# A change to a kernel

A Trainium2 kernel in raw Bass. Each change is traced through the code before it is run; then its result is given, and at the end why.

## The reference

~~~python
import numpy as np
import jax
import jax.numpy as jnp
def _softmax(x, axis=-1):
    return jax.nn.softmax(x, axis=axis)
def _gelu(x):
    return jax.nn.gelu(x, approximate=True)
def _silu(x):
    return jax.nn.silu(x)
def _sigmoid(x):
    return jax.nn.sigmoid(x)
def _layernorm(x, axis=-1, eps=1e-05):
    m = jnp.mean(x, axis=axis, keepdims=True)
    v = jnp.var(x, axis=axis, keepdims=True)
    return (x - m) / jnp.sqrt(v + eps)
def _scatter_add(tgt, idx, src, axis=0):
    return tgt.at[idx].add(src)
def _segment_sum(src, seg, n):
    return jax.ops.segment_sum(src, seg, n)
kernel_name = 'mk_adaln_d1_jaxref_r8_b5e2ff'
def setup_inputs(seed: int=0):
    np.random.seed(seed)
    _w = jnp.asarray
    def _L0_attn_setup():
        import jax, jax.numpy as jnp
        import numpy as np
        N_HEADS = 16
        PALACE_PERIOD = 8
        def _palace_mask(T, inter_palace_weight):
            idx = jnp.arange(T) % PALACE_PERIOD
            intra = idx[:, None] == idx[None, :]
            w = jax.nn.sigmoid(inter_palace_weight)
            return jnp.where(intra, jnp.float32(1.0), w)
        key = jax.random.key(seed)
        B, T, D = (2, 256, 128)
        x = jax.random.normal(key, (B, T, D), dtype=jnp.float32)
        inter_palace_weight = jnp.array(0.1, dtype=jnp.float32)
        return {'x': x, 'inter_palace_weight': inter_palace_weight}
    _L0_attn_in = _L0_attn_setup()
    def _L0_ffn_setup():
        import jax, jax.numpy as jnp
        import numpy as np
        HIDDEN = 128
        NUM_EXPERTS = 16
        TOP_K = 6
        EPS = 1e-10
        key = jax.random.key(seed)
        k1, k2, k3, k4 = jax.random.split(key, 4)
        tokens = jax.random.normal(k1, (4, 256, HIDDEN), dtype=jnp.float32)
        bound = 1.0 / np.sqrt(HIDDEN)
        router_w = jax.random.uniform(k2, (NUM_EXPERTS, HIDDEN), jnp.float32, -bound, bound)
        router_b = jax.random.uniform(k3, (NUM_EXPERTS,), jnp.float32, -bound, bound)
        expert_w = jax.random.normal(k4, (NUM_EXPERTS, HIDDEN, HIDDEN), dtype=jnp.float32) / np.sqrt(HIDDEN)
        return {'tokens': tokens, 'router_w': router_w, 'router_b': router_b, 'expert_w': expert_w}
    _L0_ffn_in = _L0_ffn_setup()
    _L0_c = _w((lambda *s: np.random.randn(*s).astype(np.float32) * 0.05)(8, 128))
    _L0_wmod = _w((lambda *s: np.random.randn(*s).astype(np.float32) * 0.05)(128, 6 * 128) * 128 ** (-0.5))
    _d = {'L0_attn_x': _L0_attn_in['x'], 'L0_attn_inter_palace_weight': _L0_attn_in['inter_palace_weight'], 'L0_ffn_router_w': _L0_ffn_in['router_w'], 'L0_ffn_router_b': _L0_ffn_in['router_b'], 'L0_ffn_expert_w': _L0_ffn_in['expert_w'], 'L0_c': _L0_c, 'L0_wmod': _L0_wmod}
    _x0 = _d['L0_attn_x']
    _d['L0_attn_x'] = jax.random.normal(jax.random.fold_in(jax.random.key(seed), 1), (8, 512, 128), dtype=_x0.dtype)
    del _x0
    return _d
def reference(L0_attn_x, L0_attn_inter_palace_weight, L0_ffn_router_w, L0_ffn_router_b, L0_ffn_expert_w, L0_c, L0_wmod):
    def _L0_attn_ref(x, inter_palace_weight):
        import jax, jax.numpy as jnp
        import numpy as np
        N_HEADS = 16
        PALACE_PERIOD = 8
        def _palace_mask(T, inter_palace_weight):
            idx = jnp.arange(T) % PALACE_PERIOD
            intra = idx[:, None] == idx[None, :]
            w = jax.nn.sigmoid(inter_palace_weight)
            return jnp.where(intra, jnp.float32(1.0), w)
        B, T, D = x.shape
        H = N_HEADS
        hd = D // H
        scale = hd ** (-0.5)
        q = x.reshape(B, T, H, hd).transpose(0, 2, 1, 3)
        scores = jnp.einsum('bhqd,bhkd->bhqk', q, q) * scale
        m = _palace_mask(T, inter_palace_weight)
        attn = jax.nn.softmax(scores * m, axis=-1)
        out = jnp.einsum('bhqk,bhkd->bhqd', attn, q)
        return out.transpose(0, 2, 1, 3).reshape(B, T, D)
    def _L0_ffn_ref(tokens, router_w, router_b, expert_w):
        import jax, jax.numpy as jnp
        import numpy as np
        HIDDEN = 128
        NUM_EXPERTS = 16
        TOP_K = 6
        EPS = 1e-10
        B, S, H = tokens.shape
        E = expert_w.shape[0]
        T = B * S
        logits = jnp.einsum('bsh,eh->bse', tokens, router_w) + router_b
        probs = jax.nn.softmax(logits, axis=-1)
        top_p, top_i = jax.lax.top_k(probs, TOP_K)
        top_p = top_p / (jnp.sum(top_p, axis=-1, keepdims=True) + EPS)
        x = tokens.reshape(T, H)
        flat_i = top_i.reshape(T, TOP_K)
        flat_p = top_p.reshape(T, TOP_K)
        gate = jnp.zeros((T, E), dtype=flat_p.dtype)
        gate = gate.at[jnp.arange(T)[:, None], flat_i].add(flat_p)
        acc = jnp.maximum(jnp.sum(gate, axis=-1), EPS)
        out = jnp.zeros_like(x)
        for e in range(E):
            out = out + x @ expert_w[e] * gate[:, e:e + 1]
        out = (out / acc[:, None]).reshape(B, S, H)
        out = out + EPS * jnp.sum(top_p, axis=-1, keepdims=True)
        return out
    x = L0_attn_x
    mod = (_silu(L0_c) @ L0_wmod).reshape(L0_c.shape[0], 6, 1, -1)
    sa, ca, ga, sb, cb, gb = (mod[:, 0], mod[:, 1], mod[:, 2], mod[:, 3], mod[:, 4], mod[:, 5])
    ga = (2 * (ga >= 0) - 1) * jnp.maximum(jnp.abs(ga), 0.25)
    gb = (2 * (gb >= 0) - 1) * jnp.maximum(jnp.abs(gb), 0.25)
    h = _layernorm(x, axis=-1) * (1 + ca) + sa
    x = x + ga * _L0_attn_ref(h, L0_attn_inter_palace_weight)
    h = _layernorm(x, axis=-1) * (1 + cb) + sb
    x = x + gb * _L0_ffn_ref(h, L0_ffn_router_w, L0_ffn_router_b, L0_ffn_expert_w)
    return x
_drawn_inputs = setup_inputs
def setup_inputs(seed=0):
    import zlib
    import numpy as np
    out = dict(_drawn_inputs(seed))
    spreads = {}
    factors = {'L0_ffn_router_b': 3.039}
    for name, (base, spread) in spreads.items():
        noise = np.random.default_rng([zlib.crc32(name.encode()), seed]).standard_normal(out[name].shape)
        drawn = base * np.exp(spread * noise) if base else spread * noise
        out[name] = jnp.asarray(drawn.astype(out[name].dtype))
    for name, factor in factors.items():
        out[name] = (out[name] * factor).astype(out[name].dtype)
    return out
~~~

## The kernel

This version passes the check below. Parts that the changes do not touch are left out, as marked.

~~~python
from contextlib import ExitStack
import numpy as np
import concourse.bass as bass
from concourse import mybir
F32 = mybir.dt.float32
BF16 = mybir.dt.bfloat16
I32 = mybir.dt.int32
ALU = mybir.AluOpType
ACT = mybir.ActivationFunctionType
AX_X = mybir.AxisListType.X
P = 128
HEADS, HD = 16, 8
RES = 8
HG = 4
TOPK = 6
LN_EPS, FFN_EPS = 1e-5, 1e-10
# ... lines 17 to 21 left out
def adaln_block(nc, x, ipw, router_w, router_b, expert_w, c, wmod, out):
    B, T, D = x.shape
    E = expert_w.shape[0]
    NT = T // P
    NG = HEADS // HG
    UNITS = HG * NT // 2
    BU = NG * UNITS
    RB = T // RES
    CE = 4
    CPT = E // CE
    CHUNKS = NT * CPT
    assert D == P and T == 512 and NT == 4 and HEADS * HD == D
# ... lines 34 to 43 stand in the diff
        return on, sum(drain_on_vec(*c) == on for c in upto)
    assert HEAD_N + sum(TAIL.values()) == CHUNKS
    def tokens(t, b, half):
        return t[b].rearrange("(j i two) d -> two j i d", i=NT, two=2)[half]
    keys_scr = nc.dram_tensor("keys_scr", (B, HEADS, len(SLOTS), HD, T), BF16, kind="Internal").ap()
    qry_scr = nc.dram_tensor("qry_scr", (B, 2, HEADS, 3, HD, T), BF16, kind="Internal").ap()
    guard_scr = nc.dram_tensor("guard_scr", (B, HEADS, 3, T), BF16, kind="Internal").ap()
    ctx = ExitStack()
    with ctx:
        def sb(name, shape, dt=F32):
            return ctx.enter_context(nc.sbuf_tensor(name, shape, dt))
        def sem(name):
            return ctx.enter_context(nc.semaphore(name))
        xt = sb("xt", [P, B, NT, D])
# ... lines 58 to 62 left out
        c_in = sb("c_in", [B, D])
        rw_in = sb("rw_in", [E, D])
        wmod_sb = sb("wmod_sb", [D, 6 * D])
        cT = sb("cT", [D, B])
        c_exp = sb("c_exp", [D, B])
        siluT = sb("siluT", [D, B])
        rwT = sb("rwT", [D, E])
        rb = sb("rb", [P, E])
        we = sb("we", [D, E, D])
        modT = sb("modT", [D, 6, B])
        gates = sb("gates", [D, 3, B])
        gate_tmp = sb("gate_tmp", [D, 2, B])
        gate_rows = sb("gate_rows", [P, 3, B, D])
# ... lines 76 to 84 left out
        xs = sb("xs", [P, NT, D])
        h3 = sb("h3", [D, 3, T])
        hres = sb("hres", [D, 3, T])
        parts = sb("parts", [D, 3, 3, T], BF16)
        sq = sb("sq", [D, T])
        g_neg = sb("g_neg", [HEADS, T])
        g_res = sb("g_res", [HEADS, T])
        g_parts = sb("g_parts", [HEADS, 3, T], BF16)
        h_one = sb("h_one", [D, T])
        blk = sb("blk", [P, 2, RES])
        rowmax = sb("rowmax", [P, NT, HEADS])
        keys = sb("keys", [P, 2, HG, T], BF16)
        qry_w = sb("qry_w", [P, 2, HG, T], BF16)
        qry_c = sb("qry_c", [P, 2, HG, T], BF16)
        vals = sb("vals", [P, NT, HEADS, VW])
        probs = sb("probs", [P, 2, HG, NT, T])
        o_sb = sb("o_sb", [P, T])
        rden = sb("rden", [P, NT, HG])
        att = sb("att", [P, NT, HG, HD])
        att_step = sb("att_step", [P, NT, HG * HD])
        xs2 = sb("xs2", [P, NT, D])
# ... lines 106 to 112 stand in the diff
        pz = sb("pz", [P, 6, NT])
        prb = sb("prb", [P, NT, E + 2])
        top8 = sb("top8", [P, NT, 8])
# ... lines 116 to 123 stand in the diff
        ps = ctx.enter_context(nc.psum_tensor("ps", [P, 8, T], F32))
        SUMS, TURN, EXPERT = 4, 5, 6
        consts_in = sem("consts_in")
        small_in = sem("small_in")
        rb_in = sem("rb_in")
# ... lines 129 to 171 left out
        added = sem("added")
# ... lines 173 to 177 left out
        expd = sem("expd")
        summed = sem("summed")
        sums_out = sem("sums_out")
# ... lines 181 to 191 left out
        expert = sem("expert")
        expert_used = sem("expert_used")
        y_done = sem("y_done")
        pool_fin = sem("pool_fin")
        drain_vec = sem("drain_vec")
        drain_act = sem("drain_act")
        last_pair = sem("last_pair")
        last_y = sem("last_y")
        last_chain = sem("last_chain")
        y_out = sem("y_out")
        def after(eng, s, n):
            if not (isinstance(n, int) and n <= 0):
                eng.wait_ge(s, n)
        def apart(eng, s, n):
            after(eng, s, n)
            if not isinstance(n, int):
                eng.nop(nofuse=True)
        class Chain:
# ... lines 210 to 213 left out
            def link(self, ins, alone=False):
                self.k += 1
                ins.then_inc(self.s, 1)
                (apart if alone else after)(self.eng, self.s, self.n * self.per + self.k)
# ... lines 218 to 234 left out
        tail_chunks = chunk_list(TAIL, HEAD_N)
        STORES = 16 * (len(SLOTS) + 2 * 3)
        def units(hh, spread):
            if spread:
                return [(2 * (hh % 2) + j, hh // 2) for j in range(2)]
# ... lines 240 to 250 stand in the diff
        def newton(eng, chain, n, nrt, seeded_s, done):
            eng.wait_ge(seeded_s, n + 1)
            chain.start(eng, n)
            y, u = nrt[:, 2, :], nrt[:, 3, :]
            for k in range(3):
                chain.link(eng.tensor_tensor(u, y, y, ALU.mult))
                chain.link(eng.tensor_tensor(u, u, nrt[:, 1, :], ALU.mult), alone=True)
                chain.link(eng.tensor_scalar(u, u, 1.5, None, ALU.add))
                ins = eng.tensor_tensor(y, y, u, ALU.mult)
# ... lines 260 to 265 left out
        def _(sp):
            def load_x(b, done):
                for half in range(2):
                    sp.dma_start(xt[half * RB:half * RB + RB, b, :, :], tokens(x, b, half)).then_inc(done, 16)
            load_x(0, x0_in)
            sp.dma_start(wmod_sb[:, :], wmod).then_inc(consts_in, 16)
            def store(b):
                for part, done in enumerate((hi_done, mid_done, split_done)):
                    apart(sp, done, 3 * b + 1)
                    for slot, (kp, _) in enumerate(SLOTS):
                        if kp == part:
                            sp.dma_start(keys_scr[b, :, slot], parts[:, 0, kp, :]).then_inc(stored, 16)
# ... lines 278 to 283 left out
            def load(b, t):
                slot, h0 = t % 2, HG * t
                done = loaded[slot]
                k = keys_scr[b, h0:h0 + HG].rearrange("h s d n -> (s d) h n")
                sp.dma_start(keys[0:ROWS, slot, :, :], k).then_inc(done, 16)
                for v, dst in ((0, qry_w), (1, qry_c)):
                    row = 0
                    for n in (3, 2, 1):
                        q = qry_scr[b, v, h0:h0 + HG, 0:n].rearrange("h a d n -> (a d) h n")
                        sp.dma_start(dst[row:row + n * HD, slot, :, :], q).then_inc(done, 16)
                        row += n * HD
            def load_guard(b, t):
                slot, h0 = t % 2, HG * t
                g = guard_scr[b, h0:h0 + HG].rearrange("h a n -> a h n")
                sp.dma_start(qry_w[ROWS:ROWS + 3, slot, :, :], g).then_inc(loaded[slot], 16)
            def put_out(b):
                apart(sp, y_done, b + 1)
                for half in range(2):
                    sp.dma_start(tokens(out, b, half), xt[half * RB:half * RB + RB, b, :, :]).then_inc(y_out, 16)
# ... lines 303 to 331 left out
            sp.dma_start(rb[:, :], bass.AP(router_b.tensor, 0, [[0, P], [1, E]])).then_inc(rb_in, 16)
            sp.dma_start(we[:, :, :], expert_w.rearrange("e d n -> d e n")).then_inc(we_in, 16)
# ... lines 334 to 337 left out
            for i in range(NT):
                sp.wait_ge(last_y, i + 1)
                for half in range(2):
                    sp.dma_start(tokens(out, B - 1, half)[:, i], xt[half * RB:half * RB + RB, B - 1, i, :]).then_inc(
# ... lines 342 to 344 left out
        def _(pool):
# ... lines 346 to 361 left out
            def squares(n):
                pool.wait_ge(hT_done, n + 1)
                after(pool, guard_psum, n)
                pool.tensor_tensor(sq[:, :], h3[:, 0, :], h3[:, 0, :], ALU.mult).then_inc(sq_done, 1)
# ... lines 366 to 370 left out
            def add(n, q):
                i, cc = divmod(q, CPT)
                if cc:
                    k = n * NT * (CPT - 1) + i * (CPT - 1) + cc - 1
                    pool.wait_ge(expert_used, n * CHUNKS + q + 1)
                    after(pool, added, k)
                    pool.tensor_tensor(acc[:, i], acc[:, i], gated[:, (i * (CPT - 1) + cc - 1) % 2],
                                       ALU.add).then_inc(added, 1)
            def body(b, tail, head, prep):
                for s in range(16):
                    if s == 0 and not (isinstance(b, int) and b == 0):
                        put_vals(b, NG - 2)
                    if s == 1 and prep:
                        newton(pool, nwt, b + 1, nr, seeded, rstd_done)
                    if s == 4:
                        put_vals(b, NG - 1)
# ... lines 387 to 396 left out
                    if tail:
                        for q in tail_chunks[s]:
                            add(b - 2, q)
                    if head:
                        for q in (head_chunks if prep else last_head_chunks)[s]:
                            add(b - 1, q)
            def base(n):
                apart(pool, xs_done, n + 1)
                pool.tensor_tensor(xt[:, n], xt[:, n], rows(1, n), ALU.add).then_inc(based, 1)
# ... lines 406 to 410 left out
            squares(0)
            pool.wait_ge(zeroed, 2)
            put(pool.memset(vals[:, :, :, HD:HD + 1], 1.0))
            for t in range(NG - 1):
                put_vals(0, t)
# ... lines 416 to 451 stand in the diff
            act.dma_start(rw_in[:, :], router_w).then_inc(small_in, 16)
            act.dma_start(wcol[:, 0:1], bass.AP(ipw.tensor, 0, [[0, P], [1, 1]])).then_inc(small_in, 16)
            act.wait_ge(small_in, 48)
            act.activation(wcol[:, 1:2], wcol[:, 0:1], ACT.Exp, scale=-1.0).then_inc(act_set, 1)
            act.wait_ge(dve_set, 1)
            act.activation(c_exp[:, :], cT[:, :], ACT.Exp, scale=-1.0).then_inc(act_set, 1)
            def h_out(n):
                act.wait_ge(hT_turned, n + 1)
                after(act, split_done, 3 * n)
                after(act, sq_done, n)
                after(act, guard_psum, n)
                act.activation(h3[:, 0, :], ps[:, TURN, :], ACT.Identity, bias=modT[:, 0, bass.ds(n, 1)],
                               scale=modT[:, 1, bass.ds(n, 1)]).then_inc(hT_done, 1)
            def first_parts(n):
                after(act, stored, n * STORES)
# ... lines 467 to 473 left out
            def guard_first(n):
                act.wait_ge(guard_read, n + 1)
                after(act, guard_stored, 16 * n)
# ... lines 477 to 480 left out
            def gate_row(n):
                k, half = divmod(n, 2)
                act.wait_ge(rows_done, n + 1)
                src = ps[:, EXPERT + n % 2, :].rearrange("p (b d) -> p b d", d=D)
# ... lines 485 to 492 stand in the diff
                act.activation(pex[:, :, :], lgt[:, :, :], ACT.Exp).then_inc(pex_done, 1)
            def sums_copy(g):
                act.wait_ge(summed, g + 1)
                after(act, sums_turned, g)
                act.activation(o_sb[:, :], ps[:, SUMS, :], ACT.Copy).then_inc(sums_out, 1)
            def exps(b, t, hh, spread):
                if hh == 0:
                    after(act, summed, b * NG + t - 1)
                for j, (head, p) in enumerate(units(hh, spread)):
                    u = t * UNITS + 2 * hh + j
                    act.wait_ge(scored, b * BU + u + 1)
                    bank = 2 * j
                    act.activation(probs[:, t % 2, head, 2 * p:2 * p + 2, :], ps[:, bank:bank + 2, :],
                                   ACT.Exp, scale=SCALE).then_inc(expd, 1)
            def body(b, tail, head, prep):
                for s in range(16):
                    t, hh = divmod(s, HG)
                    first = isinstance(b, int) and b * NG + t < 2
                    if hh == 0 and not first:
                        sums_copy(b * NG + t - 2)
                    exps(b, t, hh, t == NG - 1 and not prep)
# ... lines 514 to 533 left out
            for n in range(6):
                gate_row(n)
            schedule(act, body)
            def gate_chunk(dst, n, q):
                i, cc = divmod(q, CPT)
# ... lines 539 to 557 stand in the diff
            act.wait_ge(y_done, B - 2)
# ... lines 559 to 567 stand in the diff
                if n == B - 1:
                    drain_chunk(n, q)
        @block.vector
        def _(dve):
            n_setup = [0]
            def link(ins):
                n_setup[0] += 1
                ins.then_inc(dve_chain, 1)
                dve.wait_ge(dve_chain, n_setup[0])
            prep_c, res_c, gate_c, fin_c = Chain(prep_chain), Chain(res_chain), Chain(gate_chain), Chain(fin_chain, per=3)
            def moments(chain, src, stats, mv, nrt, seeded_s):
# ... lines 579 to 584 left out
                chain.link(dve.tensor_scalar(nrt[:, 0, :], mv[:, :, 1], LN_EPS, None, ALU.add))
                dve.tensor_scalar(nrt[:, 1, :], nrt[:, 0, :], -0.5, None, ALU.mult)
                chain.link(dve.tensor_scalar(nrt[:, 4, :].bitcast(I32), nrt[:, 0, :].bitcast(I32), 1, None,
                                             ALU.arith_shift_right))
                dve.tensor_scalar(nrt[:, 2, :].bitcast(I32), nrt[:, 4, :].bitcast(I32), -1.0,
                                  float(0x5F3759DF), ALU.mult, ALU.add).then_inc(seeded_s, 1)
            def normalise(dst, src, mv, nrt, done):
                for i in range(NT):
                    ins = dve.tensor_scalar(dst[:, i, :], src[:, i, :], mv[:, i, 0:1], nrt[:, 2, i:i + 1],
                                            ALU.subtract, ALU.mult)
                ins.then_inc(done, 1)
            def prep_ln(n):
                prep_c.start(dve, n)
                moments(prep_c, xt[:, n], stats, mv, nr, seeded)
            def prep_xs(n):
                dve.wait_ge(rstd_done, n + 1)
                after(dve, vals_done, n * NG)
                after(dve, hT_turned, n)
                prep_c.end()
                normalise(xs, xt[:, n], mv, nr, xs_done)
            def scale_h(n):
                dve.wait_ge(hT_done, n + 1)
                for k in range(2):
                    dve.tensor_scalar(h3[:, 1 + k, :], h3[:, 0, :], wcol[:, 2 + k:3 + k], None,
                                      ALU.mult).then_inc(scaled_done, 1)
# ... lines 610 to 619 left out
            def true_max(n):
                with dve.Fori(0, HEADS) as h:
                    dve.tensor_scalar(h_one[:, :], h3[:, 0, :], head_sel[:, bass.ds(h, 1)], None,
                                      ALU.mult).then_inc(one_done, 1)
                    for i in range(NT):
# ... lines 625 to 629 left out
                        dve.tensor_tensor(blk[:, 1, :], blk[:, 0, :], mask_w[:, i, :],
                                          ALU.mult).then_inc(one_used, 1)
# ... lines 632 to 636 left out
            def guard_out(n):
                dve.wait_ge(guard_psum, n + 1)
                dve.tensor_scalar(g_neg[:, :], ps[0:HEADS, TURN, :], -1.0, None, ALU.mult).then_inc(guard_read, 1)
# ... lines 640 to 646 left out
            def finish_group(b, t):
# ... lines 648 to 652 left out
                dve.tensor_tensor(att[:, :, :, :], src[:, :, :, 0:HD],
                                  rden[:, :, :].unsqueeze(3).to_broadcast([P, NT, HG, HD]),
                                  ALU.mult).then_inc(att_done, 1)
                dve.wait_ge(att_done, g + 1)
                dve.tensor_tensor(att_step[:, :, :], att[:, :, :, :].rearrange("p i h d -> p i (h d)"),
                                  rows(0, b)[:, :, cols], ALU.mult).then_inc(den_chain, 1)
                dve.wait_ge(den_chain, 2 * g + 2)
                apart(dve, based, b + 1)
                dve.tensor_tensor(xt[:, b, :, cols], xt[:, b, :, cols], att_step[:, :, :],
                                  ALU.add).then_inc(x2_done, 1)
            def second_moments(n):
                apart(dve, x2_done, (n + 1) * NG)
                res_c.start(dve, n)
                moments(res_c, xt[:, n], stats2, mv2, nr2, seeded2)
            def second_ln(n):
                dve.wait_ge(rstd2_done, n + 1)
                after(dve, h2_turned, n)
                normalise(xs2, xt[:, n], mv2, nr2, xs2_done)
                res_c.end()
            def wide(t_, n_=E):
                return t_.unsqueeze(2).to_broadcast([P, NT, n_])
            def router(n):
                dve.wait_ge(logits, n + 1)
                gate_c.start(dve, n)
                lp = ps[:, TURN, 0:NT * E].rearrange("p (i e) -> p i e", e=E)
                dve.tensor_tensor(lgt[:, :, :], lp, rb[:, :].unsqueeze(1).to_broadcast([P, NT, E]),
                                  ALU.add).then_inc(logits_read, 1)
                dve.wait_ge(logits_read, n + 1)
                gate_c.link(dve.tensor_reduce(lmx[:, :], lgt[:, :, :], AX_X, ALU.max))
                dve.tensor_tensor(lgt[:, :, :], lgt[:, :, :], wide(lmx[:, :]), ALU.subtract).then_inc(lgt_done, 1)
            def router_gates(n):
                dve.wait_ge(pex_done, n + 1)
                gate_c.link(dve.tensor_reduce(pz[:, 0, :], pex[:, :, :], AX_X, ALU.add))
                gate_c.link(dve.reciprocal(pz[:, 1, :], pz[:, 0, :]))
                gate_c.link(dve.tensor_tensor(prb[:, :, 0:E], pex[:, :, :], wide(pz[:, 1, :]), ALU.mult), alone=True)
                for i in range(NT):
                    ins = dve.max(top8[:, i, :], prb[:, i, 0:E])
                gate_c.link(ins)
                gate_c.link(dve.tensor_copy(top8[:, :, TOPK:8], prb[:, :, E:E + 2]), alone=True)
                for i in range(NT):
                    ins = dve.match_replace(rest[:, i, :], top8[:, i, :], prb[:, i, :], 0.0)
                gate_c.link(ins)
                gate_c.link(dve.tensor_tensor(gsel[:, :, :], prb[:, :, 0:E], rest[:, :, 0:E], ALU.subtract))
                gate_c.link(dve.tensor_reduce(pz[:, 2, :], gsel[:, :, :], AX_X, ALU.add))
                gate_c.link(dve.tensor_scalar(pz[:, 2, :], pz[:, 2, :], FFN_EPS, None, ALU.add))
# ... lines 698 to 709 stand in the diff
                k = i * (CPT - 1) + cc - 1
                dve.wait_ge(expert, n * CHUNKS + q + 1)
                if cc:
# ... lines 713 to 726 stand in the diff
                fin_c.link(dve.tensor_tensor(ffn_step[:, :, :], ffn_row[:, :, :], rows(2, n), ALU.mult))
                dve.tensor_tensor(xt[:, n], xt[:, n], ffn_step[:, :, :], ALU.add).then_inc(y_done, 1)
                dve.wait_ge(y_done, n + 1)
                fin_c.end()
            dve.memset(own[:, :, :], 0.0).then_inc(dve_chain, 1)
            dve.memset(prb[:, :, E:E + 1], -1.0).then_inc(dve_chain, 1)
            dve.memset(prb[:, :, E + 1:E + 2], -2.0).then_inc(dve_chain, 1)
# ... lines 734 to 744 left out
            dve.tensor_copy(cT[:, :], ps[:, TURN, 0:B]).then_inc(dve_set, 1)
            link(dve.tensor_copy(rwT[:, :], ps[:, TURN, B:B + E]))
            dve.wait_ge(act_set, 2)
            link(dve.tensor_scalar(c_exp[:, :], c_exp[:, :], 1.0, None, ALU.add))
            link(dve.reciprocal(c_exp[:, :], c_exp[:, :]))
            dve.tensor_tensor(siluT[:, :], cT[:, :], c_exp[:, :], ALU.mult).then_inc(dve_set, 1)
            link(dve.tensor_scalar(wcol[:, 1:2], wcol[:, 1:2], 1.0, None, ALU.add))
            link(dve.reciprocal(wcol[:, 2:3], wcol[:, 1:2]))
            link(dve.tensor_scalar(wcol[:, 3:4], wcol[:, 2:3], -1.0, 1.0, ALU.mult, ALU.add))
            prep_xs(0)
            dve.tensor_scalar(mask_w[:, :, :], own[:, :, :], wcol[:, 3:4], wcol[:, 2:3], ALU.mult,
                              ALU.add).then_inc(dve_set, 1)
            dve.wait_ge(pe_set, 2)
            link(dve.tensor_copy(modT[:, :, :], ps[:, EXPERT, 0:6 * B].rearrange("p (k b) -> p k b", b=B)))
            dve.tensor_scalar(modT[:, 4, :], modT[:, 4, :], 1.0, None, ALU.add).then_inc(dve_chain, 1)
            dve.tensor_scalar(modT[:, 1, :], modT[:, 1, :], 1.0, None, ALU.add).then_inc(dve_chain, 1)
# ... lines 761 to 786 left out
            for k, col in ((0, 2), (1, 5)):
                dst = gates[:, 2 * k, :]
# ... lines 789 to 795 left out
            for n in range(6):
                k, half = divmod(n, 2)
                after(dve, rows_done, n - 1)
                dve.tensor_tensor(acc[:, n % 2, :, :], ident[:, :].unsqueeze(1).to_broadcast([P, 4, P]),
                                  gates[:, k, 4 * half:4 * half + 4].unsqueeze(2).to_broadcast([P, 4, P]),
                                  ALU.mult).then_inc(diag_set, 1)
# ... lines 802 to 804 left out
            def body(b, tail, head, prep):
                for s in range(16):
# ... lines 807 to 822 left out
                    if s == 9 and head:
                        second_ln(b - 1)
# ... lines 825 to 843 left out
                            experts(b - 1, q)
                    if s == 15 and isinstance(b, int) and b == 0:
                        dve.wait_ge(x_in, 32 * (B - 2))
                        dve.wait_ge(rb_in, 16)
            schedule(dve, body)
# ... lines 849 to 882 stand in the diff
                n_last[0] += 1
                ins.then_inc(last_chain, 1)
                dve.wait_ge(last_chain, n_last[0])
            def finish_tile(i):
                if i < NT - 1:
                    dve.wait_ge(last_pair, 2 * i + 2)
                else:
                    wait_drained(dve, B - 1, CHUNKS - 2)
# ... lines 891 to 904 stand in the diff
                    drain_chunk(B - 1, CPT - 1)
                else:
                    finish_tile(i - 1)
            drain_chunk(B - 1, CHUNKS - 1)
            finish_tile(NT - 1)
        @block.tensor
        def _(pe):
            mm = pe.matmul
            def turn4(src, done):
                for i in range(NT):
                    ins = pe.transpose(ps[:, TURN, i * P:(i + 1) * P], src(i), ident[:, :])
# ... lines 916 to 919 left out
            def prep_guard(n):
                with pe.If(unsafe_v):
                    with pe.Fori(0, HEADS) as h:
                        pe.wait_ge(one_done, n * HEADS + h + 1)
                        for i in range(NT):
# ... lines 925 to 927 left out
                            mm(ps[:, EXPERT + 1, :], h_one[:, i * P:(i + 1) * P], h3[:, 0, :], start=True,
                               stop=True).then_inc(one_score, 1)
                    pe.wait_ge(rowmax_done, n + 1)
                    for i in range(NT):
                        ins = pe.transpose(ps[0:HEADS, TURN, i * P:(i + 1) * P], rowmax[:, i, :], ident[:, :])
                    ins.then_inc(guard_psum, 1)
                with pe.Else():
                    pe.wait_ge(sq_done, n + 1)
                    mm(ps[0:HEADS, TURN, :], head_sel[:, :], sq[:, :], start=True,
                       stop=True).then_inc(guard_psum, 1)
            def scores(b, t, hh, spread):
                if hh == 0:
                    pe.wait_ge(loaded[t % 2], (b * 2 + t // 2 + 1) * 8 * 16)
                for j, (head, p) in enumerate(units(hh, spread)):
                    u = t * UNITS + 2 * hh + j
                    after(pe, expd, b * BU + u - 1)
                    for k in range(2):
                        bank, i = 2 * j + k, 2 * p + k
                        lo, sl = i * P, t % 2
                        mm(ps[:, bank, :], keys[:, sl, head, lo:lo + P], qry_w[:, sl, head, :], start=True, stop=False,
                           skip_group_check=True)
                        for r in range(2):
                            at = lo + r * RB
                            ins = mm(ps[r * RB:(r + 1) * RB, bank, at:at + RB], keys[:, sl, head, at:at + RB],
                                     qry_c[:, sl, head, at:at + RB], start=False, stop=True, skip_group_check=True)
                    ins.then_inc(scored, 1)
            def sums(g, t, i, spread=False):
                if i == 0:
                    pe.wait_ge(vals_done, g + 1)
                    pe.wait_ge(expd, (g + 1) * UNITS - (UNITS // 2 if spread else 0))
                    after(pe, sums_out, g)
                if i == NT // 2 and spread:
                    pe.wait_ge(expd, (g + 1) * UNITS)
                for hh in range(HG):
                    ins = mm(ps[VW * hh:VW * hh + VW, SUMS, :], vals[:, i, HG * t + hh, :],
                             probs[:, t % 2, hh, i, :], start=(i == 0), stop=(i == NT - 1), skip_group_check=True)
                if i == NT - 1:
                    ins.then_inc(summed, 1)
            def sums_turn(g):
                pe.wait_ge(sums_out, g + 1)
                turn4(lambda i: o_sb[:, i * P:(i + 1) * P], sums_turned)
            def h2_turn(n):
                pe.wait_ge(xs2_done, n + 1)
                turn4(lambda i: xs2[:, i, :], h2_turned)
# ... lines 972 to 983 stand in the diff
            pe.transpose(ps[:, TURN, 0:B], c_in[:, :], ident[0:B, 0:B])
            pe.transpose(ps[:, TURN, B:B + E], rw_in[:, :], ident[0:E, 0:E]).then_inc(pe_set, 1)
            pe.wait_ge(consts_in, 16)
            pe.wait_ge(dve_set, 2)
            for k in range(6):
                ins = mm(ps[:, EXPERT, k * B:(k + 1) * B], wmod_sb[:, k * D:(k + 1) * D], siluT[:, :],
# ... lines 990 to 993 left out
            for k in range(2):
                ins = pe.transpose(ps[0:1, EXPERT + 1, k * P:(k + 1) * P], bound[:, k:k + 1], ident[:, :])
# ... lines 996 to 1001 left out
            for n in range(6):
                pe.wait_ge(diag_set, n + 1)
                after(pe, act_set, 2 + n - 1)
                mm(ps[:, EXPERT + n % 2, :], ones[:, :], acc[:, n % 2, :, :], start=True,
# ... lines 1006 to 1008 left out
            def body(b, tail, head, prep):
                for s in range(16):
                    t, hh = divmod(s, HG)
                    g = b * NG + t
                    scores(b, t, hh, t == NG - 1 and not prep)
                    if not (isinstance(b, int) and g < 1):
                        sums(g - 1, (t - 1) % NG, hh)
                    if hh == 1 and not (isinstance(b, int) and g < 2):
                        if t < 2:
                            after(pe, att_done, g - 2)
                        elif t == 2:
                            pe.wait_ge(guard_read, b + 2) if prep else pe.wait_ge(att_done, b * NG)
                        elif head:
# ... lines 1022 to 1025 left out
                    if s == 6 and prep:
                        after(pe, att_done, b * NG)
# ... lines 1028 to 1031 left out
                    if s == 10 and head:
                        pe.wait_ge(att_done, b * NG + 1)
# ... lines 1034 to 1042 left out
                    if s == 15 and isinstance(b, int) and b == 0:
                        pe.wait_ge(act_set, 8)
                        pe.wait_ge(we_in, 16)
            schedule(pe, body)
            last = B * NG - 1
# ... lines 1048 to 1063 stand in the diff
            sums(last, NG - 1, 1, spread=True)
            pe.wait_ge(att_done, last - 1)
            sums_turn(last - 1)
            sums(last, NG - 1, 2, spread=True)
            sums(last, NG - 1, 3, spread=True)
# ... lines 1069 to 1082 stand in the diff
        "L0_c", "L0_wmod"]
def kernel(**inputs):
    import concourse.bacc as _bacc
    from concourse.bass_utils import run_bass_kernel_spmd as _run
    nc = _bacc.Bacc("TRN2", target_bir_lowering=False, num_devices=1)
# ... lines 1088 to 1098 left out
~~~

## The check

Each version is built for the chip and then run in the instruction-level simulator with its race detector on. The run must end, and the outputs must be finite and agree with the reference within bounds. A version can fail by a data race, a semaphore race, a deadlock, NaN or inf, wrong values, a read of memory that it has not written, or a refusal by the build. The simulator fills memory that was never written with NaN and refuses most reads of bytes that still belong to an earlier tile.

## Change 1, to the kernel above

~~~diff
--- before.py
+++ after.py
@@ -34,10 +34,11 @@
     TAIL = {0: 2, 1: 1, 2: 2, 3: 2, 4: 1, 5: 1, 6: 1, 7: 1, 8: 1, 10: 1}
     HEAD = {13: 1, 14: 1, 15: 1}
     HEAD_N = sum(HEAD.values())
+    DRAIN_VEC = (11, 12, 13)
     LAST_HEAD = {13: 1, 14: 2, 15: 1}
     DRAIN = [(B - 2, q) for q in range(sum(LAST_HEAD.values()), CHUNKS)] + [(B - 1, q) for q in range(CHUNKS)]
     def drain_on_vec(n, q):
-        return q % 2 == 0 if n == B - 2 else q % CPT == 0 or q in (CPT - 1, CHUNKS - 1)
+        return q in DRAIN_VEC if n == B - 2 else q % CPT == 0 or q in (CPT - 1, CHUNKS - 1)
     def drained(n, q):
         on = drain_on_vec(n, q)
         upto = DRAIN[:DRAIN.index((n, q)) + 1]
@@ -106,7 +107,6 @@
         nr2 = sb("nr2", [P, 5, NT])
         ffn_row = sb("ffn_row", [P, NT, D])
         ffn_step = sb("ffn_step", [P, NT, D])
-        h2 = sb("h2", [D, T])
         lgt = sb("lgt", [P, NT, E])
         lmx = sb("lmx", [P, NT])
         pex = sb("pex", [P, NT, E])
@@ -116,8 +116,9 @@
         rest = sb("rest", [P, NT, E + 2])
         gsel = sb("gsel", [P, NT, E])
         gate = sb("gate", [P, NT, E])
-        gate_n = sb("gate_n", [P, NT, E])
-        eps_row = sb("eps_row", [P, NT])
+        h2_of = [sb("h2_last", [D, T]), sb("h2", [D, T])]
+        gate_of = [sb("gate_last", [P, NT, E]), sb("gate_n", [P, NT, E])]
+        eps_of = [sb("eps_last", [P, NT]), sb("eps_row", [P, NT])]
         acc = sb("acc", [P, NT, CE, D])
         gated = sb("gated", [P, 2, CE, D])
         acc2 = sb("acc2", [P, NT, 2, D])
@@ -240,11 +241,16 @@
             return [(hh, 0), (hh, 1)]
         def rows(k, n):
             return gate_rows[:, k, bass.ds(n, 1), :].to_broadcast([P, NT, D])
-        last_w = probs[:, :, :, :, :].rearrange("p a b c n -> p (a b c n)")[:, 0:CHUNKS * CE * D].rearrange(
-            "p (i c e d) -> p i c e d", i=NT, c=CPT, e=CE)
-        DRAIN_BANKS = [EXPERT, EXPERT + 1, 0, 1, 2, 3, SUMS]
+        def drain_w(n):
+            slot = (NG - 1) % 2 if n == B - 1 else (NG - 2) % 2
+            return probs[:, slot].rearrange("p a b n -> p (a b n)").rearrange(
+                "p (i c e d) -> p i c e d", i=NT, c=CPT, e=CE)
+        last_w = drain_w(B - 1)
+        def other(n):
+            return 0 if isinstance(n, int) and n == B - 1 else 1
+        DRAIN_BANKS = [0, 1, 2, 3, EXPERT, EXPERT + 1]
         def drain_bank(n, q):
-            return EXPERT + q % 2 if n == B - 2 else DRAIN_BANKS[q % len(DRAIN_BANKS)]
+            return DRAIN_BANKS[DRAIN.index((n, q)) % len(DRAIN_BANKS)]
         def wait_drained(eng, n, q):
             on, count = drained(n, q)
             eng.wait_ge(drain_vec if on else drain_act, count)
@@ -416,36 +422,38 @@
             pool.wait_ge(act_set, 8)
             base(0)
             schedule(pool, body)
-            for n, q in DRAIN:
+            n = B - 2
+            for q in range(DRAIN[0][1], CHUNKS):
                 i, cc = divmod(q, CPT)
-                if n == B - 2 and cc:
-                    k = n * NT * (CPT - 1) + i * (CPT - 1) + cc - 1
+                if cc:
                     wait_drained(pool, n, q)
                     if (n, i * CPT) in DRAIN:
                         wait_drained(pool, n, i * CPT)
-                    pool.wait_ge(added, k)
-                    pool.tensor_tensor(acc[:, i], acc[:, i], gated[:, (i * (CPT - 1) + cc - 1) % 2],
-                                       ALU.add).then_inc(added, 1)
-            n = B - 2
+                    pool.wait_ge(added, n * NT * (CPT - 1) + i * (CPT - 1) + cc - 1)
+                    pool.tensor_tensor(acc[:, i], acc[:, i], drain_w(n)[:, i, cc], ALU.add).then_inc(added, 1)
+            def pair(k):
+                i, cc = k // 2, 2 * (k % 2)
+                wait_drained(pool, B - 1, CPT * i + cc)
+                wait_drained(pool, B - 1, CPT * i + cc + 1)
+                pool.tensor_tensor(last_w[:, i, cc], last_w[:, i, cc], last_w[:, i, cc + 1],
+                                   ALU.add).then_inc(last_pair, 1)
             pool.wait_ge(added, (n + 1) * NT * (CPT - 1))
             pool.wait_ge(y_done, n)
             pool.tensor_tensor(acc2[:, :, :, :], acc[:, :, 0:2, :], acc[:, :, 2:4, :], ALU.add).then_inc(pool_fin, 1)
             pool.wait_ge(pool_fin, 1)
             pool.tensor_tensor(ffn_row[:, :, :], acc2[:, :, 0, :], acc2[:, :, 1, :], ALU.add).then_inc(pool_fin, 1)
             pool.wait_ge(pool_fin, 2)
-            pool.tensor_tensor(ffn_row[:, :, :], ffn_row[:, :, :], eps_row[:, :].unsqueeze(2).to_broadcast([P, NT, D]),
-                               ALU.add).then_inc(pool_fin, 1)
+            pool.tensor_tensor(ffn_row[:, :, :], ffn_row[:, :, :],
+                               eps_of[1][:, :].unsqueeze(2).to_broadcast([P, NT, D]), ALU.add).then_inc(pool_fin, 1)
             pool.wait_ge(pool_fin, 3)
+            pair(0)
             pool.tensor_tensor(ffn_step[:, :, :], ffn_row[:, :, :], rows(2, n), ALU.mult).then_inc(pool_fin, 1)
             pool.wait_ge(pool_fin, 4)
+            pair(1)
             pool.tensor_tensor(xt[:, n], xt[:, n], ffn_step[:, :, :], ALU.add).then_inc(y_done, 1)
             pool.wait_ge(y_done, n + 1)
-            for k in range(CHUNKS // 2 - 1):
-                i, cc = k // 2, 2 * (k % 2)
-                wait_drained(pool, B - 1, CPT * i + cc)
-                wait_drained(pool, B - 1, CPT * i + cc + 1)
-                pool.tensor_tensor(last_w[:, i, cc], last_w[:, i, cc], last_w[:, i, cc + 1],
-                                   ALU.add).then_inc(last_pair, 1)
+            for k in range(2, CHUNKS // 2 - 1):
+                pair(k)
         @block.scalar
         def _(act):
             act.dma_start(c_in[:, :], c).then_inc(small_in, 16)
@@ -485,8 +493,9 @@
                 act.activation(gate_rows[:, k, 4 * half:4 * half + 4, :], src, ACT.Copy).then_inc(act_set, 1)
             def h2_out(n):
                 act.wait_ge(h2_turned, n + 1)
-                after(act, expert, n * CHUNKS)
-                act.activation(h2[:, :], ps[:, TURN, :], ACT.Identity, bias=modT[:, 3, bass.ds(n, 1)],
+                if other(n):
+                    after(act, expert, n * CHUNKS)
+                act.activation(h2_of[other(n)][:, :], ps[:, TURN, :], ACT.Identity, bias=modT[:, 3, bass.ds(n, 1)],
                                scale=modT[:, 4, bass.ds(n, 1)]).then_inc(h2_done, 1)
             def router_exp(n):
                 act.wait_ge(lgt_done, n + 1)
@@ -539,19 +548,12 @@
                 for e in range(CE):
                     at = CE * cc + e
                     ins = act.activation(dst[:, e, :], ps[:, drain_bank(n, q), e * D:(e + 1) * D], ACT.Copy,
-                                         scale=gate_n[:, i, at:at + 1])
+                                         scale=gate_of[other(n)][:, i, at:at + 1])
                 return ins
             def drain_chunk(n, q):
                 i, cc = divmod(q, CPT)
                 act.wait_ge(expert, n * CHUNKS + q + 1)
-                if n == B - 1:
-                    dst = last_w[:, i, cc]
-                elif cc:
-                    k = i * (CPT - 1) + cc - 1
-                    act.wait_ge(added, n * NT * (CPT - 1) + k - 1)
-                    dst = gated[:, k % 2]
-                else:
-                    dst = acc[:, i]
+                dst = acc[:, i] if n == B - 2 and cc == 0 else drain_w(n)[:, i, cc]
                 gate_chunk(dst, n, q).then_inc(drain_act, 1)
             sums_copy(B * NG - 2)
             act.wait_ge(expert_used, (B - 2) * CHUNKS + DRAIN[0][1])
@@ -559,9 +561,12 @@
             mine = [c for c in DRAIN if not drain_on_vec(*c)]
             sums_copy(B * NG - 1)
             for n, q in mine:
-                if n == B - 2:
+                if n == B - 2 and q < DRAIN_VEC[0]:
                     drain_chunk(n, q)
             h2_out(B - 1)
+            for n, q in mine:
+                if n == B - 2 and q > DRAIN_VEC[0]:
+                    drain_chunk(n, q)
             router_exp(B - 1)
             wait_drained(act, B - 1, 0)
             for n, q in mine:
@@ -698,12 +703,10 @@
                 gate_c.link(dve.reciprocal(pz[:, 3, :], pz[:, 2, :]))
                 gate_c.link(dve.tensor_tensor(gate[:, :, :], gsel[:, :, :], wide(pz[:, 3, :]), ALU.mult))
                 gate_c.link(dve.tensor_reduce(pz[:, 4, :], gate[:, :, :], AX_X, ALU.add))
-                if isinstance(n, int) and n == B - 1:
-                    dve.wait_ge(pool_fin, 3)
-                dve.tensor_scalar(eps_row[:, :], pz[:, 4, :], FFN_EPS, None, ALU.mult)
+                dve.tensor_scalar(eps_of[other(n)][:, :], pz[:, 4, :], FFN_EPS, None, ALU.mult)
                 gate_c.link(dve.tensor_scalar(pz[:, 5, :], pz[:, 4, :], FFN_EPS, None, ALU.max))
                 gate_c.link(dve.reciprocal(pz[:, 0, :], pz[:, 5, :]))
-                gate_c.link(dve.tensor_tensor(gate_n[:, :, :], gate[:, :, :], wide(pz[:, 0, :]), ALU.mult))
+                gate_c.link(dve.tensor_tensor(gate_of[other(n)][:, :, :], gate[:, :, :], wide(pz[:, 0, :]), ALU.mult))
                 gate_c.end()
             def experts(n, q):
                 i, cc = divmod(q, CPT)
@@ -713,14 +716,14 @@
                     after(dve, added, n * NT * (CPT - 1) + k - 1)
                 dst = gated[:, k % 2] if cc else acc[:, i]
                 src = ps[:, EXPERT + q % 2, :].rearrange("p (e d) -> p e d", d=D)
-                g = gate_n[:, i, CE * cc:CE * cc + CE].unsqueeze(2).to_broadcast([P, CE, D])
+                g = gate_of[other(n)][:, i, CE * cc:CE * cc + CE].unsqueeze(2).to_broadcast([P, CE, D])
                 dve.tensor_tensor(dst, src, g, ALU.mult).then_inc(expert_used, 1)
             def finish_sums(n):
                 dve.wait_ge(added, (n + 1) * NT * (CPT - 1))
                 fin_c.start(dve, n)
                 fin_c.link(dve.tensor_tensor(acc2[:, :, :, :], acc[:, :, 0:2, :], acc[:, :, 2:4, :], ALU.add))
                 for i in range(NT):
-                    ins = dve.scalar_tensor_tensor(ffn_row[:, i, :], acc2[:, i, 0, :], eps_row[:, i:i + 1],
+                    ins = dve.scalar_tensor_tensor(ffn_row[:, i, :], acc2[:, i, 0, :], eps_of[1][:, i:i + 1],
                                                    acc2[:, i, 1, :], ALU.add, ALU.add)
                 fin_c.link(ins)
             def finish(n):
@@ -849,34 +852,19 @@
             def drain_chunk(n, q):
                 i, cc = divmod(q, CPT)
                 dve.wait_ge(expert, n * CHUNKS + q + 1)
-                if n == B - 1:
-                    dst = last_w[:, i, cc]
-                elif cc:
-                    k = i * (CPT - 1) + cc - 1
-                    dve.wait_ge(added, n * NT * (CPT - 1) + k - 1)
-                    dst = gated[:, k % 2]
-                else:
-                    dst = acc[:, i]
+                dst = drain_w(n)[:, i, cc]
                 src = ps[:, drain_bank(n, q), :].rearrange("p (e d) -> p e d", d=D)
-                g = gate_n[:, i, CE * cc:CE * cc + CE].unsqueeze(2).to_broadcast([P, CE, D])
+                g = gate_of[other(n)][:, i, CE * cc:CE * cc + CE].unsqueeze(2).to_broadcast([P, CE, D])
                 dve.tensor_tensor(dst, src, g, ALU.mult).then_inc(drain_vec, 1)
-            mine = [q for n, q in DRAIN if n == B - 2 and drain_on_vec(n, q)]
             nwt2 = Chain(nwt2_chain, per=11)
             finish_group(B - 1, NG - 2)
-            drain_chunk(B - 2, mine[0])
             finish_group(B - 1, NG - 1)
-            drain_chunk(B - 2, mine[1])
             second_moments(B - 1)
-            drain_chunk(B - 2, mine[2])
             newton(dve, nwt2, B - 1, nr2, seeded2, rstd2_done)
-            for q in mine[3:]:
+            second_ln(B - 1)
+            for q in DRAIN_VEC:
                 drain_chunk(B - 2, q)
-            second_ln(B - 1)
             router(B - 1)
-            for n, q in DRAIN:
-                if n == B - 2 and not drain_on_vec(n, q):
-                    last_act_q = q
-            wait_drained(dve, B - 2, last_act_q)
             router_gates(B - 1)
             n_last = [0]
             def link_last(ins):
@@ -891,14 +879,12 @@
                     wait_drained(dve, B - 1, CHUNKS - 1)
                     link_last(dve.tensor_tensor(last_w[:, i, 2], last_w[:, i, 2], last_w[:, i, 3], ALU.add))
                     dve.wait_ge(last_pair, 2 * i + 1)
-                if i == 0:
-                    dve.wait_ge(y_done, B - 1)
                 link_last(dve.tensor_tensor(last_w[:, i, 1], last_w[:, i, 0], last_w[:, i, 2], ALU.add))
-                link_last(dve.tensor_tensor(acc2[:, i], last_w[:, i, 1, 0:2], last_w[:, i, 1, 2:4], ALU.add))
-                link_last(dve.scalar_tensor_tensor(ffn_row[:, i, :], acc2[:, i, 0, :], eps_row[:, i:i + 1],
-                                                   acc2[:, i, 1, :], ALU.add, ALU.add))
-                link_last(dve.tensor_tensor(ffn_step[:, i, :], ffn_row[:, i, :], gate_rows[:, 2, B - 1, :], ALU.mult))
-                dve.tensor_tensor(xt[:, B - 1, i], xt[:, B - 1, i], ffn_step[:, i, :], ALU.add).then_inc(last_y, 1)
+                link_last(dve.tensor_tensor(last_w[:, i, 3, 0:2], last_w[:, i, 1, 0:2], last_w[:, i, 1, 2:4], ALU.add))
+                link_last(dve.scalar_tensor_tensor(last_w[:, i, 3, 2], last_w[:, i, 3, 0], eps_of[0][:, i:i + 1],
+                                                   last_w[:, i, 3, 1], ALU.add, ALU.add))
+                link_last(dve.tensor_tensor(last_w[:, i, 3, 3], last_w[:, i, 3, 2], gate_rows[:, 2, B - 1, :], ALU.mult))
+                dve.tensor_tensor(xt[:, B - 1, i], xt[:, B - 1, i], last_w[:, i, 3, 3], ALU.add).then_inc(last_y, 1)
             for i in range(NT):
                 drain_chunk(B - 1, CPT * i)
                 if i == 0:
@@ -972,12 +958,12 @@
             def route(n):
                 pe.wait_ge(h2_done, n + 1)
                 for i in range(NT):
-                    ins = mm(ps[:, TURN, i * E:(i + 1) * E], h2[:, i * P:(i + 1) * P], rwT[:, :], start=True, stop=True)
+                    ins = mm(ps[:, TURN, i * E:(i + 1) * E], h2_of[other(n)][:, i * P:(i + 1) * P], rwT[:, :], start=True, stop=True)
                 ins.then_inc(logits, 1)
             def experts(n, q):
                 i, cc = divmod(q, CPT)
                 after(pe, expert_used, n * CHUNKS + q - 1)
-                mm(ps[:, EXPERT + q % 2, :], h2[:, i * P:(i + 1) * P], we[:, CE * cc:CE * cc + CE, :], start=True,
+                mm(ps[:, EXPERT + q % 2, :], h2_of[other(n)][:, i * P:(i + 1) * P], we[:, CE * cc:CE * cc + CE, :], start=True,
                    stop=True).then_inc(expert, 1)
             pe.wait_ge(pool_set, 4)
             pe.wait_ge(small_in, 48)
@@ -1048,16 +1034,13 @@
             def drain_chunk(n, q):
                 i, cc = divmod(q, CPT)
                 at = DRAIN.index((n, q))
-                if n == B - 2:
-                    before = DRAIN[at - 2] if at >= 2 else None
-                    pe.wait_ge(expert_used, min(n * CHUNKS + q - 1, n * CHUNKS + DRAIN[0][1]))
+                if at == 0:
+                    pe.wait_ge(expd, B * BU)
+                if at < len(DRAIN_BANKS):
+                    pe.wait_ge(expert_used, DRAIN[0][0] * CHUNKS + DRAIN[0][1])
                 else:
-                    before = (n, q - len(DRAIN_BANKS)) if q >= len(DRAIN_BANKS) else None
-                    if q < 2:
-                        before = (B - 2, CHUNKS - 2 + q)
-                if before:
-                    wait_drained(pe, *before)
-                mm(ps[:, drain_bank(n, q), :], h2[:, i * P:(i + 1) * P], we[:, CE * cc:CE * cc + CE, :], start=True,
+                    wait_drained(pe, *DRAIN[at - len(DRAIN_BANKS)])
+                mm(ps[:, drain_bank(n, q), :], h2_of[other(n)][:, i * P:(i + 1) * P], we[:, CE * cc:CE * cc + CE, :], start=True,
                    stop=True).then_inc(expert, 1)
             rest_q = [q for n, q in DRAIN if n == B - 2]
             sums(last, NG - 1, 0, spread=True)
@@ -1069,14 +1052,16 @@
             drain_chunk(B - 2, rest_q[0])
             pe.wait_ge(att_done, last)
             sums_turn(last)
-            for q in rest_q[1:]:
+            for q in rest_q[1:9]:
                 drain_chunk(B - 2, q)
             pe.wait_ge(att_done, last + 1)
             h2_turn(B - 1)
+            for q in rest_q[9:11]:
+                drain_chunk(B - 2, q)
             pe.wait_ge(h2_done, B)
             route(B - 1)
-            pe.wait_ge(expd, B * BU)
-            pe.wait_ge(sums_out, last + 1)
+            for q in rest_q[11:]:
+                drain_chunk(B - 2, q)
             for q in range(CHUNKS):
                 drain_chunk(B - 1, q)
 _INS = ["L0_attn_x", "L0_attn_inter_palace_weight", "L0_ffn_router_w", "L0_ffn_router_b", "L0_ffn_expert_w",
~~~

### Trace

1. The hunks in order.
- Constants: `DRAIN_VEC = (11, 12, 13)` decides which chunks of batch B-2 go to VectorE.
- Buffers: `h2`, `gate_n` and `eps_row` each become a pair (`h2_of`, `gate_of`, `eps_of`).
- Helpers: `drain_w(n)` views a slot of `probs`; `other(n)` picks the copy; `DRAIN_BANKS` becomes [0,1,2,3,6,7], indexed by position in `DRAIN`.
- Pool: adds for B-2 read `drain_w(n)[:, i, cc]`; `pair(0)` and `pair(1)` move earlier; eps comes from `eps_of[1]`.
- ScalarE: `h2_out` writes the chosen copy; `gate_chunk` reads `gate_of`; `drain_chunk` has a new `dst`; the B-2 chunks split around `h2_out`.
- VectorE: `router_gates` and `experts` use the pairs; `drain_chunk` has a new `dst`; order changes; waits on `pool_fin`, the last ScalarE chunk and `y_done` go; `finish_tile` keeps intermediates in `last_w[:, i, 3]`.
- TensorE: `route` and `experts` use `h2_of`; `drain_chunk` waits change; chunk order changes.

2. Numbers. B=8, NT=4, CPT=4, CHUNKS=16, CE=4, NG=4, BU=32. `LAST_HEAD` sums to 4, so `DRAIN` is (6,4)..(6,15) at positions 0..11, then (7,0)..(7,15) at 12..27. `drain_on_vec(6, q)` is true for 11, 12, 13. ScalarE takes 4..10, 14, 15.

3. View shape. `probs[:, slot]` holds 4*4*512 = 8192 elements, and i*c*e*d = 4*4*4*128 = 8192. B-1 uses slot 1, B-2 uses slot 0. Is slot 0 still being read? Its last readers are `sums` for t=2, issued in body steps 12..15. `sums(last, ...)` reads slot 1 and is wholly issued before `drain_chunk(B - 2, rest_q[0])`. The Trainium skill states that matmuls complete in program order, and every drain write waits on `expert` from a later matmul. Both slots are free of readers; the writes of `exps` are covered by `pe.wait_ge(expd, B * BU)`. This closes.

4. PSUM banks. Position 0 (q=4) takes bank 0 after expd 256; positions 1..3 take banks 1..3 and 4, 5 take banks 6, 7. Positions below 6 wait for expert_used 6*16+4 = 100, so the four head chunks have left banks 6 and 7. Position 6 (q=10, bank 0) waits for (6,4). Position 12, (7,0) in bank 0, waits for (6,10). Position 16, (7,4) in bank 6, waits for (6,14). The last, position 27 in bank 3, waits for position 21. SUMS leaves the list, so dropping the `sums_out` wait exposes nothing.

5. Do the counts match engine order? `drained` counts entries of one engine in `DRAIN` order. ScalarE drains 4..10, then 14, 15, then its B-1 chunks. VectorE drains 11, 12, 13, then its B-1 chunks. Both follow `DRAIN`, so no count is met by the wrong chunk.

6. Cycle hunt. TensorE issues q=4, `sums_turn(last)`, q=5..12, `h2_turn`, q=13, 14, `route`, q=15, then B-1. Before `h2_turn` the waits are on q=4, 5, 6, all ScalarE drains ahead of `h2_out`. VectorE reaches `second_ln(B - 1)` without any drain, giving xs2_done. q=13 waits for q=7, q=14 for q=8, both before `h2_out`. `route` needs h2_done, which ScalarE raises after q=10 and h2_turned. VectorE drains q=13 before `router`, and q=13 precedes `route`. (7,1) waits for q=11 on VectorE, already drained. No cycle. Pool's early `pair(0)` waits for (7,0) and (7,1), and VectorE no longer waits on Pool's pool_fin or y_done before these. This closes too.

7. Private copies. TensorE still reads batch 6's h2 for q=13..15 while ScalarE writes `h2_last`; ScalarE reads `gate_n` for q=14, 15 while VectorE writes `gate_last`. `eps_last` is written before `finish_tile` reads it in VectorE order with linked waits between. B-1's first ScalarE drain waits for (7,0), itself a VectorE op after `gate_last` is complete. The dropped waits guarded only the shared buffers.

8. Where does each chunk of batch 6 land, and who sums it? ScalarE: `dst = acc[:, i] if n == B - 2 and cc == 0 else drain_w(n)[:, i, cc]`. q=4 goes to acc[:, 1], q=8 to acc[:, 2]; 5, 6, 7, 9, 10, 14, 15 go to the slot. VectorE: `dst = drain_w(n)[:, i, cc]`, with no acc branch. q=11 is i=2, cc=3, correct. q=13 is i=3, cc=1, correct. q=12 is divmod(12, 4) = (3, 0): a cc=0 chunk, and it goes to drain_w(6)[:, 3, 0].

9. Does Pool pick up drain_w(6)[:, 3, 0]? Its loop runs `if cc:` only, so q=12 is skipped. At q=13 it waits for (6,13) and (6,12), then adds `acc[:, i]` with `drain_w(n)[:, i, cc]`, that is acc[:, 3] + drain_w[:, 3, 1]. q=14 and q=15 add columns 2 and 3. Nothing reads drain_w(6)[:, 3, 0], and nothing writes acc[:, 3] for batch 6. The removed VectorE branch `dst = acc[:, i]` was the one that served cc=0 chunks.

10. What does acc[:, 3] hold at q=13? Batch 5's q=12 went there through `experts` (`dst = gated[:, k % 2] if cc else acc[:, i]`), and Pool accumulated batch 5's q=13..15 onto it. So the result for tile 3 of batch 6 is batch 5's whole sum plus experts 4..15 of batch 6, without experts 0..3. It is initialised and finite. Is the stale read ordered? Pool's own adds run in an `added` chain, and VectorE's `finish_sums(5)` read finishes through its chain long before its drain of q=13, which Pool waits for. No race reports first.

11. Size of the error. `gb` has magnitude at least 0.25, and the expert sum is a weighted mix of normalised rows through matrices scaled by 1/sqrt(128), of order a few tenths to one. A foreign batch's full sum on 128 tokens of `out[6]` is a gross error, not rounding.

12. `finish_tile` reuse of `last_w[:, i, 3]`: pair 2i+1 reads column 3 on Pool, and VectorE waits for last_pair 2i+2 before overwriting it. For i=3 VectorE does that pair itself, linked, and waits for last_pair 7. Closed.

13. Space grows by 2048+256+16 = 2320 bytes per partition. Some allocations are in left-out lines, so the total cannot be formed; `probs` is reused, not enlarged.

14. Ranking: the only fault found is q=12 of batch B-2 written where nothing sums it, with acc[:, 3] stale. It occurs on every schedule and leaves finite numbers. The banks, counts, waits and queue orders close. The forecast is that the run completes and tile 3 of batch 6 mismatches the reference.

Verdict before the run: it gives wrong values (chance of passing: 3 in 100).

### Result

The version gave wrong values.

~~~text
output 0 (8, 512, 128): relative error 2.169e-02 (under 2e-2 is asked for); farthest at (6, 487, 54): 0.22108453512191772 for 0.7789372801780701
~~~

## Trying a fix

Steps 8 to 10 found this fault. The message's farthest point (6, 487, 54) confirms it: 487 = 60*8 + 3*2 + 1, hence batch B-2, tile 3, whose chunk q=12 VectorE misplaces. The error 2.169e-02 exceeds 2e-2.

~~~diff
--- before.py
+++ after.py
@@ -853,5 +853,5 @@
                 i, cc = divmod(q, CPT)
                 dve.wait_ge(expert, n * CHUNKS + q + 1)
-                dst = drain_w(n)[:, i, cc]
+                dst = acc[:, i] if n == B - 2 and cc == 0 else drain_w(n)[:, i, cc]
                 src = ps[:, drain_bank(n, q), :].rearrange("p (e d) -> p e d", d=D)
                 g = gate_of[other(n)][:, i, CE * cc:CE * cc + CE].unsqueeze(2).to_broadcast([P, CE, D])
~~~

Chunk 12 now replaces batch 5's sum in `acc[:, 3]`, and Pool already waits for it before the add of q=13. VectorE's earlier read in `finish_sums(5)` is linked, after `added` covered Pool's batch 5 adds, so the new write is ordered. No count or space changes. ScalarE has the same branch, and B-1 keeps its slot. A second value error hidden by this one remains a small risk. Chance of passing: 94 in 100.

The patched version passed the check.

The run confirms that the destination alone made the values wrong; the patched version was not run on a chip. The patch cures the fault: chunk 12 again replaces the stale sum, with no added wait and nothing given up. That `finish_sums(5)` comes earlier rests on left-out lines, since its call is not printed.

## Why change 1 failed

The rule comes from the code: for batch B-2 Pool adds into `acc[:, i]` only under `if cc:`, so a tile's cc = 0 chunk must overwrite `acc[:, i]`, whichever engine drains it. In the kernel before the change, VectorE's `else` branch with `dst = acc[:, i]` protected q = 12. A chip would be harmed too: the wrong address and the missing term are plain data flow (not run on a chip).

The trace in hindsight. The forecast before the first run was right, and steps 8 to 10 decided it. Recounted banks, positions, waits and the 2320 bytes agree with the code. Step 7 overstates two overlaps, though its conclusion stands. TensorE issues q = 15 only after `pe.wait_ge(h2_done, B)`, so only q = 13 and 14 can overlap the write of `h2_last`. ScalarE's q = 14 and 15 come before its `router_exp(B - 1)`, and VectorE's `router_gates` waits for the `pex_done` raised there, so those reads of `gate_n` do not overlap the write of `gate_last`. Step 9's "nothing writes acc[:, 3] for batch 6" holds only of the first value, since Pool's adds of q = 13 to 15 do write there. Step 11 speaks of the one tile of 32 that q = 12 feeds; over the whole output the error passed the bound only narrowly. The patched version differs only in the `dst` line, so its pass in the simulator bears out the closed doubts over banks, drain counts, cycles and `last_w` reuse. Step 13 left the space total open because allocations are left out; that the version built settles it.

To carry over. When chunks are reassigned between engines and a destination branch is simplified, list each engine's chunks with their (i, cc) and match every destination to the line that sums it, above all the chunk that overwrites the accumulator.
